# A change to a kernel

A Trainium2 kernel in raw Bass. Each change is traced through the code before it is run; then its result is given, and at the end why.

## The kernel

This version passes the check below. Parts that the changes do not touch are left out, as marked.

~~~python
import numpy as np
import concourse.bass as bass
from concourse import mybir
from contextlib import ExitStack
F32 = mybir.dt.float32
BF16 = mybir.dt.bfloat16
I32 = mybir.dt.int32
U32 = mybir.dt.uint32
ALU = mybir.AluOpType
ACT = mybir.ActivationFunctionType
AX = mybir.AxisListType
ds = bass.ds
STAGES = ("ffn0", "mamba", "ffn0", "ffn1", "attn", "ffn1")
P = 128
D = 128
BATCH, SEQ = 4, 1024
TOK = BATCH * SEQ
NT = TOK // P
# ... lines 19 to 24 left out
ME, MH = 4, 4
ZW, CW = 256, 512
HD = ZW // MH
MEH = ME * MH
NM = ME + MEH
# ... lines 30 to 32 left out
class Signal:
    def __init__(self, nc, ctx, name, unit=1, lead=LEAD):
        self.sem = ctx.enter_context(nc.semaphore(name))
        self.unit = unit
        self.base = self.lead = lead * unit
    def at(self, n):
        return n * self.unit + self.base
    def close(self, total):
        self.base += total * self.unit
# ... lines 42 to 67 left out
def bcast(ap, axis, n):
    shape = list(ap.shape)
    return ap.unsqueeze(axis).to_broadcast(shape[:axis] + [n] + shape[axis:])
# ... lines 71 to 120 left out
def normalised(k, back, router, nr, loads, keep_rows):
# ... lines 122 to 132 left out
    rows = k.xn_rows.rearrange("(p t) d -> p t d", t=NT)
    ps_t, ps_r = k.ps[:, 0:2, :], k.ps[:, 2:4, :]
    k.start()
    with nc.Block() as block:
# ... lines 137 to 173 left out
        def _(sp):
# ... lines 175 to 177 left out
            if keep_rows:
                for g in range(NG):
                    sp.wait_ge(xn_ready.sem, xn_ready.at(g + 1))
                    sp.dma_start(rows[:, g * GRP:(g + 1) * GRP, :], xn[:, g * GRP:(g + 1) * GRP, :]).then_inc(stored.sem, 16)
# ... lines 182 to 238 left out
def take_back(k, dve, g, top, back, returned):
    if not top:
        return
    V = k.nc.vector
# ... lines 243 to 249 left out
    for c in range(top):
        for j in range(GRP):
            t = g * GRP + j
            xt = k.x[:, t * D:(t + 1) * D]
            ins = V.scalar_tensor_tensor(xt, back[:, g, c, j, :], k.gate[:, c, t:t + 1], xt, ALU.mult, ALU.add)
# ... lines 255 to 266 left out
def route(k, top, slots, alone):
# ... lines 268 to 278 left out
    V = nc.vector
    k.start()
    with nc.Block() as block:
        @block.vector
        def _(dve):
            do = Chain(dve, own)
            logit, eq, sel = L3, r3[4], [r3[0], r3[1]]
            for c in range(top):
                do(V.tensor_reduce(k.best[:, c, :], logit, AX.X, ALU.max))
                do(V.tensor_tensor(eq, logit, bcast(k.best[:, c, :], 2, NE), ALU.is_equal))
                do(V.tensor_tensor(eq, eq, bcast(k.falling[:, :], 1, NT), ALU.mult))
                do(V.tensor_reduce(k.small[:, 0:NT], eq, AX.X, ALU.max))
                do(V.tensor_tensor(sel[c], eq, bcast(k.small[:, 0:NT], 2, NE), ALU.is_equal))
                if c + 1 < top:
                    do(V.scalar_tensor_tensor(r3[3], sel[c], -1e30, L3, ALU.mult, ALU.add))
# ... lines 294 to 317 left out
            do(V.tensor_tensor(e3[3], e3[2], bcast(k.e8[:, 2, :], 2, NT), ALU.add))
# ... lines 319 to 326 left out
            do(V.tensor_scalar(k.erow[:, 0:slots], k.iota[:, 0:slots], k.e8[:, 1, 1:2], None, ALU.is_ge))
            for e in range(2, NE):
                do(V.scalar_tensor_tensor(k.erow[:, 0:slots], k.iota[:, 0:slots], k.e8[:, 1, e:e + 1],
                                          k.erow[:, 0:slots], ALU.is_ge, ALU.add))
# ... lines 331 to 368 left out
    V = k.nc.vector
# ... lines 370 to 379 left out
    V, table, own = k.nc.vector, k.ps[:, 6, 0:2 * slots], k.place_own
    do = Chain(dve, own)
# ... lines 382 to 396 left out
def open_table(k, slots):
    k.nc.tensor.matmul(k.ps[:, 6, 0:2 * slots], k.ones_bf[:, :], k.zeros_bf[:, 0:2 * slots], start=True,
                       stop=False, skip_group_check=True)
def place_tensor(k, pe, n, r, slots):
    pe.wait_ge(k.onehot.sem, k.onehot.at(n + 1))
    for j in range(GRP):
        ins = k.nc.tensor.matmul(k.ps[:, 6, 0:2 * slots], k.oh_lane[:, r, j, :], k.oh_slot[:, r, j, 0:2 * slots],
                                 start=False, stop=False, skip_group_check=True)
# ... lines 405 to 410 left out
    h1, h2, py = k.ps[:, 0:2, :], k.ps[:, 2:4, :], k.ps[:, 4:6, :]
# ... lines 412 to 471 left out
def experts(k, top, slots):
# ... lines 473 to 480 left out
    ps_t, py = k.ps[:, 0:2, 0:P], k.ps[:, 6:8, 0:D]
# ... lines 482 to 496 left out
    with nc.Block() as block:
# ... lines 498 to 556 left out
        def _(act):
# ... lines 558 to 560 left out
            def rows(s, q, n):
# ... lines 562 to 575 left out
            def step(at, expert):
                if at(0) and top == 2:
                    weights(*at(0), expert(0))
                if at(0):
                    rows(*at(0))
# ... lines 581 to 587 left out
        def _(dve):
# ... lines 589 to 597 left out
            def bias(s, q, n, e):
                dve.wait_ge(up_done.sem, up_done.at(s + 1))
                V.tensor_tensor(k.hb[:, q, :].rearrange("p (b t) -> p b t", b=FB),
                                h1[:, q, :].rearrange("p (b t) -> p b t", b=FB),
                                bcast(k.b1[:, ds(e * FB, FB)], 2, P), ALU.add).then_inc(biased.sem, 1)
# ... lines 603 to 647 left out
def attend(k, w):
# ... lines 649 to 654 left out
    scored, masked, maxed, expd, turned, pt_ready, mixed, added = (
        k.counter(f"attn_{n}") for n in ("scored", "masked", "max_ready", "exp_done", "probs_turned",
                                        "probsT_ready", "mixed", "added"))
    own = k.counter("attn_vector_step")
    with ExitStack() as stack:
        S = k.scope(stack)
# ... lines 661 to 665 left out
        keep, fill = S("keep", [P, P]), S("fill", [P, P])
# ... lines 667 to 675 left out
        with nc.Block() as block:
            @block.gpsimd
            def _(pool):
                nc.gpsimd.affine_select(out=keep[:, :], in_=k.ones[:, :], compare_op=ALU.is_ge, fill=0.0, base=0,
                                        pattern=[[-1, P]], channel_multiplier=1).then_inc(w_turned.sem, 1)
                pool.wait_ge(w_turned.sem, w_turned.at(1))
                nc.gpsimd.tensor_scalar(fill[:, :], keep[:, :], -1.0, 10000.0 / SCALE, ALU.add, ALU.mult
# ... lines 683 to 705 left out
        with nc.Block() as block:
# ... lines 707 to 732 left out
                    pe.wait_ge(pt_ready.sem, pt_ready.at(n))
                    for c in range(q + 1):
                        ins = nc.tensor.transpose(ps_t[:, c * P:(c + 1) * P], probs[:, r, c * P:(c + 1) * P], k.ident[:, :])
                    ins.then_inc(turned.sem, 1)
                def mix(b, q):
                    n, r = b * QB + q, q % 2
                    pe.wait_ge(pt_ready.sem, pt_ready.at(n + 1))
                    pe.wait_ge(added.sem, added.at(n - 1))
                    for c in range(q + 1):
                        ins = nc.tensor.matmul(ps_o[:, r, :], pT[:, r, c * P:(c + 1) * P],
                                               v[:, ds(b * QB + c, 1), :].rearrange("p a d -> p (a d)"),
                                               start=(c == 0), stop=(c == q))
                    ins.then_inc(mixed.sem, 1)
                def step(at):
                    for stage, d in ((score, 0), (mix, -2), (turn, -1)):
                        if at(d):
                            stage(*at(d))
                weave(pe, BATCH, QB, 1, 2, step)
            @block.scalar
            def _(act):
                def exponential(b, q):
                    n, r, width = b * QB + q, q % 2, (q + 1) * P
                    act.wait_ge(maxed.sem, maxed.at(n + 1))
                    act.wait_ge(turned.sem, turned.at(n - 1))
                    act.wait_ge(added.sem, added.at(n - 1))
                    nc.scalar.activation(probs[:, r, 0:width], ps_s[r][:, 0:width], ACT.Exp, scale=SCALE,
                                         bias=nmax[:, r:r + 1], accum_out=total[:, r:r + 1]).then_inc(expd.sem, 1)
                def copy(b, q):
                    n, r, width = b * QB + q, q % 2, (q + 1) * P
                    act.wait_ge(turned.sem, turned.at(n + 1))
                    act.wait_ge(mixed.sem, mixed.at(n - 1))
                    nc.scalar.copy(pT[:, r, 0:width], ps_t[:, 0:width]).then_inc(pt_ready.sem, 1)
                def step(at):
                    for stage, d in ((exponential, 0), (copy, -1)):
                        if at(d):
                            stage(*at(d))
                weave(act, BATCH, QB, 1, 2, step)
            @block.vector
            def _(dve):
                V = nc.vector
                def maximum(b, q):
                    n, r = b * QB + q, q % 2
                    last = ps_s[r][:, q * P:(q + 1) * P]
                    dve.wait_ge(scored.sem, scored.at(n + 1))
                    V.tensor_tensor(last, last, keep[:, :], ALU.mult).then_inc(own.sem, 1)
                    dve.wait_ge(own.sem, own.at(n * 3 + 1))
                    V.tensor_tensor(last, last, fill[:, :], ALU.add).then_inc(own.sem, 1)
                    dve.wait_ge(own.sem, own.at(n * 3 + 2))
                    V.tensor_reduce(top[:, r:r + 1], ps_s[r][:, 0:(q + 1) * P], AX.X, ALU.max).then_inc(own.sem, 1)
                    dve.wait_ge(own.sem, own.at(n * 3 + 3))
                    dve.wait_ge(expd.sem, expd.at(n - 1))
                    V.tensor_scalar(nmax[:, r:r + 1], top[:, r:r + 1], -SCALE, None, ALU.mult).then_inc(maxed.sem, 1)
                def add(b, q):
                    n, r = b * QB + q, q % 2
                    dve.wait_ge(mixed.sem, mixed.at(n + 1))
                    V.reciprocal(inv[:, r:r + 1], total[:, r:r + 1]).then_inc(masked.sem, 1)
                    dve.wait_ge(masked.sem, masked.at(n + 1))
                    xt = k.x[:, ds(n * D, D)]
                    V.scalar_tensor_tensor(xt, ps_o[:, r, :], inv[:, r:r + 1], xt, ALU.mult, ALU.add
                                           ).then_inc(added.sem, 1)
                def step(at):
                    for stage, d in ((maximum, 0), (add, -2)):
                        if at(d):
                            stage(*at(d))
                weave(dve, BATCH, QB, 1, 2, step)
        n = BATCH * QB
        for s in (scored, masked, maxed, expd, turned, pt_ready, mixed, added, q_ready):
            s.close(n)
        own.close(3 * n)
        w_turned.close(2)
        w_ready.close(2)
        projected.close(2 * NG)
        qk_ready.close(2 * NG)
def mamba(k, w):
    nc = k.nc
    with ExitStack() as stack:
        S = k.scope(stack)
        m = Weights()
        m.win, m.wout, m.nw = S("win", [P, ME, ZW + CW + MH]), S("wout", [P, ME, 2, D]), S("nw", [P, ME * 2])
        m.cw, m.cb = S("cw", [P, ME * 4, TAPS]), S("cb", [P, ME * 4])
# ... lines 813 to 819 stand in the diff
        m.rows = S("rows", [P, NT * P], BF16)
        in_w = w["L0_attn_in_w"]
        loads = [
            (m.win[:, :, :], in_w.rearrange("e d n -> d e n")),
            (m.wout[:, :].rearrange("p e b d -> p (e b) d"), w["L0_attn_out_w"].rearrange("e (b p) d -> p (e b) d", p=P)),
            (m.nw[:, :], w["L0_attn_norm_w"].rearrange("e (b p) -> p (e b)", p=P)),
            (m.cw[:, :, :], w["L0_attn_conv_w"].rearrange("e (b p) k -> p (e b) k", p=P)),
            (m.cb[:, :], w["L0_attn_conv_b"].rearrange("e (b p) -> p (e b)", p=P)),
            (m.dtb[:, :], w["L0_attn_dt_bias"].rearrange("e h -> (e h)").unsqueeze(0).to_broadcast([P, MEH])),
            (m.aneg[:, :], w["L0_attn_A_log"].rearrange("e h -> (e h)").unsqueeze(0).to_broadcast([P, MEH])),
        ]
        by_side = w["L0_attn_D_skip"].rearrange("e (b s) -> s (e b)", s=2)
        for side in range(2):
            loads.append((m.dsk[side * HD:(side + 1) * HD, :], by_side[side].unsqueeze(0).to_broadcast([HD, ME * 2])))
        prepare(k, k.mw[:, :], NM, loads, False)
        with ExitStack() as inner:
            mamba_scalars(k, m, k.scope(inner))
        with ExitStack() as inner:
            mamba_units(k, m, k.scope(inner))
class Weights:
    pass
# ... lines 841 to 846 stand in the diff
    parts_ready, rows_turned, rows_copied = (k.counter(f"scalars_{n}") for n in ("parts_ready", "rows_turned", "rows_copied"))
    consts, own, to_act, acted, a_ready, summed = (
        k.counter(f"scalars_{n}") for n in ("constants", "vector_step", "to_scalar", "scalar_step", "a_ready", "summed"))
    lg = k.logits[:, 0:NT * NM].rearrange("p (t n) -> p t n", n=NM)
    by_head = lambda t: t[:, :].rearrange("p (t n) -> p t n", n=MEH)
    ps_acs, ps_tot = k.ps[:, 0, :], k.ps[:, 1, :]
    k.start()
    with nc.Block() as block:
        @block.gpsimd
        def _(pool):
            G = nc.gpsimd
            do = Chain(pool, consts)
# ... lines 859 to 869 stand in the diff
                pq = m.pickQ[:, :, :].rearrange("p e (h l) -> p e h l", h=MH)
                do(G.affine_select(out=pq, in_=pq, compare_op=ALU.not_equal, fill=1.0, base=-MEH * (3 + part),
                                   pattern=[[-MH, ME], [-1, MH], [0, P]], channel_multiplier=1))
        @block.vector
        def _(dve):
            V = nc.vector
            do = Chain(dve, own)
            def on_scalar(step):
# ... lines 878 to 884 stand in the diff
            do(V.scalar_tensor_tensor(av[:, :], v[:, :], -1.0, v[:, :], ALU.mult, ALU.max))
            on_scalar(3)
            do(V.tensor_reduce(sm[:, :], rout, AX.X, ALU.add))
            do(V.reciprocal(sm[:, :], sm[:, :]))
            do(V.tensor_tensor(rout, rout, bcast(sm[:, :], 2, ME), ALU.mult))
            do(V.tensor_scalar(av[:, :], u[:, :], 1.0, None, ALU.add))
            on_scalar(4)
            do(V.tensor_scalar(av[:, :], av[:, :], -1.0, None, ALU.add))
            do(V.tensor_scalar(z0[:, :], av[:, :], 0.0, None, ALU.is_equal))
            do(V.tensor_add(av[:, :], av[:, :], z0[:, :]))
            do(V.reciprocal(av[:, :], av[:, :]))
            do(V.tensor_mul(dt[:, :], dt[:, :], av[:, :]))
            do(V.tensor_add(dt[:, :], dt[:, :], z0[:, :]))
            do(V.tensor_mul(dt[:, :], dt[:, :], u[:, :]))
            do(V.scalar_tensor_tensor(dt[:, :], v[:, :], 0.0, dt[:, :], ALU.max, ALU.add))
            do(V.tensor_scalar(u[:, :], dt[:, :], 1e-19, None, ALU.max))
            V.scalar_tensor_tensor(by_head(v), by_head(dt), -1.0, bcast(m.aneg[:, :], 1, NT), ALU.mult, ALU.mult
                                   ).then_inc(a_ready.sem, 1)
            on_scalar(5)
            dve.wait_ge(summed.sem, summed.at(1))
            acs = dt
            do(V.tensor_copy(acs[:, :], ps_acs))
            do(V.tensor_sub(q[:, :], q[:, :], acs[:, :]))
            do(V.tensor_tensor(av[:, :], q[:, :], ps_tot, ALU.add))
            on_scalar(8)
            for t in (m.ea, m.cd):
                first = t[:, :].rearrange("p (b c n) -> p b c n", b=BATCH, n=MEH)[:, :, 0, :]
                do(V.memset(first, 0.0))
            for src, first in ((acs, 0), (q, 3)):
                for part in range(3):
                    out = parts[:, :, (first + part) * MEH:(first + part + 1) * MEH]
                    do(V.tensor_copy(out, by_head(src)))
                    if part < 2:
                        do(V.tensor_tensor(by_head(src), by_head(src), out, ALU.subtract))
            dve.sem_inc(parts_ready.sem, 1)
            do(V.tensor_scalar(m.cw[:, :, :], m.cw[:, :, :], 0.5, None, ALU.mult))
            do(V.tensor_scalar(m.cb[:, :], m.cb[:, :], 0.5, None, ALU.mult))
            do(V.tensor_scalar(m.rout[:, :], m.rout[:, :], 0.5, None, ALU.mult))
            for e in range(ME):
                for b in range(2):
                    do(V.tensor_scalar(m.wout[:, e, b, :], m.wout[:, e, b, :], m.nw[:, e * 2 + b:e * 2 + b + 1],
                                       None, ALU.mult))
# ... lines 927 to 933 stand in the diff
            act.wait_ge(to_act.sem, to_act.at(1))
            do(nc.scalar.activation(m.rout[:, :], m.rout[:, :], ACT.Exp))
            do(nc.scalar.activation(u[:, :], av[:, :], ACT.Exp, scale=-1.0))
            do(nc.scalar.activation(m.aneg[:, :], m.aneg[:, :], ACT.Exp))
            act.wait_ge(to_act.sem, to_act.at(2))
            do(nc.scalar.activation(dt[:, :], av[:, :], ACT.Ln))
            act.wait_ge(to_act.sem, to_act.at(3))
            do(nc.scalar.activation(q[:, :], u[:, :], ACT.Ln))
            act.wait_ge(to_act.sem, to_act.at(4))
            do(nc.scalar.activation(m.wst[:, :], av[:, :], ACT.Exp))
            do(nc.scalar.activation(m.ea[:, :], dt[:, :], ACT.Exp))
            do(nc.scalar.activation(m.cd[:, :], ps_tot, ACT.Exp))
            with act.Fori(0, NG // 2) as i:
                for r in range(2):
                    g = i * 2 + r
                    act.wait_ge(rows_turned.sem, rows_turned.at(g + 1))
                    nc.scalar.copy(m.rows[:, ds(g * GRP * P, GRP * P)], k.ps[:, 2 + r, :]).then_inc(rows_copied.sem, 1)
            act.wait_ge(rows_copied.sem, rows_copied.at(NG))
        @block.tensor
        def _(pe):
            pe.wait_ge(consts.sem, consts.at(1))
# ... lines 955 to 961 stand in the diff
                    g = i * 2 + r
                    pe.wait_ge(rows_copied.sem, rows_copied.at(g - 1))
                    k.settle(pe)
                    for j in range(GRP):
                        ins = nc.tensor.matmul(k.ps[:, 2 + r, j * P:(j + 1) * P],
                                               parts[:, ds(g * GRP + j, 1), :].rearrange("p a n -> p (a n)"),
                                               m.identb[:, :], start=True, stop=True)
                    ins.then_inc(rows_turned.sem, 1)
    parts_ready.close(1)
# ... lines 971 to 977 stand in the diff
    summed.close(1)
def mamba_units(k, m, S):
    nc = k.nc
    NJ = SEQ // P
    NP = BATCH * ME
    NU, NB = NP * NJ, CW // P
# ... lines 984 to 998 stand in the diff
    gown, init = k.counter("batch_gain_step"), k.counter("group_init")
    piece = k.ps[:, 0:2, :].rearrange("p b n -> p (b n)")
    bankZ, bankX, bankL, bankY, bankS, bankYT = (k.ps[:, i, :] for i in range(2, 8))
    bankCB, bankO = bankX[:, 3 * P:4 * P], bankYT[:, ZW:ZW + D]
    heads = lambda t: t.rearrange("p (h d) -> p h d", h=MH)
    third = k.xn[:, :, :].rearrange("p (b j) d -> p b (j d)", b=NB)
    def channels(pas, blk):
        return third[:, blk, :] if pas % 3 == 2 else xbc[:, pas % 3, blk, :]
    def inc(ins, sig):
        ins.then_inc(sig.sem, 1)
    def wait(eng, sig, n):
        if n > 0:
            eng.wait_ge(sig.sem, sig.at(n))
    def unit(u):
        pas, j = divmod(u, NJ)
        seq, e = divmod(pas, ME)
        return pas, e, j, seq * NJ + j
    def piece_of(t, lag):
        first = t - lag + PIECE
        n = first // 2
        return n if first % 2 == 0 and 0 <= n < NP * NB else None
    steps = range(-PIECE, NU + CLOSE + 1)
    ok = lambda u: 0 <= u < NU
    k.start()
    with nc.Block() as block:
        @block.tensor
        def _(pe):
            def project(n):
                pas, blk = divmod(n, NB)
                seq, e = divmod(pas, ME)
                wait(pe, a["conv"], n)
                for half in range(2):
                    ins = nc.tensor.matmul(piece[:, half * 512:(half + 1) * 512],
                                           m.win[:, e, ZW + blk * P:ZW + (blk + 1) * P],
                                           k.xnT[:, seq * SEQ + half * 512:seq * SEQ + (half + 1) * 512],
                                           start=True, stop=True)
                inc(ins, a["proj"])
            def z_unit(u):
                _, e, _, tile = unit(u)
                wait(pe, b["z_gate"], u)
                inc(nc.tensor.matmul(bankZ[:, 0:ZW], k.xnT[:, tile * P:(tile + 1) * P], m.win[:, e, 0:ZW],
                                     start=True, stop=True), b["z"])
            def open_unit(u):
                pas, e, j, tile = unit(u)
                cols = slice(j * P, (j + 1) * P)
# ... lines 1044 to 1050 stand in the diff
                    ins = nc.tensor.transpose(bankX[:, blk * P:(blk + 1) * P], channels(pas, blk)[:, cols], k.ident[:, :])
# ... lines 1052 to 1060 stand in the diff
                inc(ins, b["exponent"])
            def mix_unit(u):
                pas, e, j, _ = unit(u)
                r, cols = u % 2, slice(j * P, (j + 1) * P)
                wait(pe, b["XB"], u + 1)
                wait(pe, b["Xw"], u + 1)
                wait(pe, b["state"], u)
                inc(nc.tensor.matmul(bankS[:, 0:ZW], XB[:, r, ZW:ZW + P], Xw[:, r, :], start=True, stop=True), b["s"])
                wait(pe, b["t2"], u)
                nc.tensor.matmul(bankY[:, ZW:2 * ZW], channels(pas, 3)[:, cols], state[:, e, :], start=True, stop=True)
                for h in range(MH):
                    hd = slice(h * HD, (h + 1) * HD)
                    if h % 2 == 0:
                        blk = h // 2
                        nc.tensor.matmul(bankY[:, blk * P:(blk + 1) * P], channels(pas, blk)[:, cols],
                                         m.diagD[:, e * 2 + blk, :], start=True, stop=False, skip_group_check=True)
                    if h == 0:
                        wait(pe, b["M"], u + 1)
                    ins = nc.tensor.matmul(bankY[:, hd], M[:, r, h * P:(h + 1) * P], XB[:, r, hd], start=False, stop=True,
                                           skip_group_check=True)
                inc(ins, b["y"])
            def turn_unit(u):
                wait(pe, b["y2"], u + 1)
                wait(pe, b["added"], u)
                for blk in range(2):
                    ins = nc.tensor.transpose(bankYT[:, blk * P:(blk + 1) * P], y2[:, u % 8, blk * P:(blk + 1) * P],
                                              k.ident[:, :])
                inc(ins, b["yT_turned"])
            def out_unit(u):
                _, e, _, _ = unit(u)
                wait(pe, b["yT"], u + 1)
                for blk in range(2):
                    ins = nc.tensor.matmul(bankO, yT[:, u % 2, blk * P:(blk + 1) * P],
                                           m.wout[:, e, blk, :], start=(blk == 0), stop=(blk == 1))
                inc(ins, b["out"])
            wait(pe, init, 1)
            for t in steps:
                if ok(t + ZLEAD):
                    z_unit(t + ZLEAD)
                if ok(t + OPEN):
                    open_unit(t + OPEN)
                if ok(t - CLOSE):
                    turn_unit(t - CLOSE)
                if ok(t):
                    mix_unit(t)
                if ok(t - CLOSE):
                    out_unit(t - CLOSE)
                if piece_of(t, 0) is not None:
                    project(piece_of(t, 0))
        @block.scalar
        def _(act):
            A = nc.scalar
            def begin(n):
                e, blk = n // NB % ME, n % NB
                c = e * NB + blk
                wait(act, a["proj"], n + 1)
                wait(act, a["silu"], n - 1)
                inc(A.activation(cv[:, n % 2, :], piece[:, :], ACT.Identity, scale=m.cw[:, c, TAPS - 1:TAPS],
                                 bias=m.cb[:, c:c + 1]), a["started"])
            def tanh_piece(n):
                wait(act, a["conv"], n + 1)
                wait(act, a["silu"], n)
                inc(A.activation(th[:, :], cv[:, n % 2, :], ACT.Tanh), a["tanh"])
            def z_unit(u):
                wait(act, b["z"], u + 1)
                wait(act, b["y2"], u - 7)
                inc(A.activation(sz[:, u % 8, :], bankZ[:, 0:ZW], ACT.Tanh, scale=0.5), b["z_tanh"])
            def open_unit(u):
                r = u % 2
                wait(act, b["x_turned"], u + 1)
                wait(act, b["y"], u - 1)
                inc(A.copy(XB[:, r, :], bankX[:, 0:ZW + P]), b["XB"])
                wait(act, b["exponent"], u + 1)
                wait(act, b["M"], u - 1)
                inc(A.activation(L[:, r, :], bankL, ACT.Exp), b["L"])
            def square(u):
                wait(act, b["y2"], u + 1)
                wait(act, b["squared"], u)
                wait(act, gain_ready, u // GRP - 1)
                inc(A.activation(sq[:, :], y2[:, u % 8, :], ACT.Square, scale=0.5 * float(ZW) ** -0.5,
                                 accum_out=ss[:, u // GRP % 2, u % GRP:u % GRP + 1]), b["squared"])
            def close_unit(u):
                wait(act, b["yT_turned"], u + 1)
                wait(act, b["out"], u - 1)
                inc(A.copy(yT[:, u % 2, :], bankYT[:, 0:ZW]), b["yT"])
            A.activation(k.spare[:, 1:2], k.zero[:, 0:1], ACT.Exp)
            for t in steps:
                if piece_of(t, 1) is not None:
                    begin(piece_of(t, 1))
                if ok(t + ZLEAD):
                    z_unit(t + ZLEAD)
                if ok(t + OPEN):
                    open_unit(t + OPEN)
                if ok(t - CLOSE):
                    close_unit(t - CLOSE)
                if piece_of(t, 2) is not None:
                    tanh_piece(piece_of(t, 2))
                if ok(t - 1):
                    square(t - 1)
        @block.vector
        def _(dve):
            V = nc.vector
            def tap(n, i):
                e, blk = n // NB % ME, n % NB
                c = e * NB + blk
                if i == 0:
                    wait(dve, a["started"], n + 1)
                else:
                    wait(dve, tap_done, 2 * n + i)
                back = TAPS - 1 - i
                out = cv[:, n % 2, back:SEQ]
                inc(V.scalar_tensor_tensor(out, piece[:, 0:SEQ - back], m.cw[:, c, i:i + 1], out, ALU.mult, ALU.add),
                    tap_done if i < 2 else a["conv"])
            def twice_sigmoid(n):
                wait(dve, a["tanh"], n + 1)
                inc(V.tensor_scalar(th[:, :], th[:, :], 1.0, None, ALU.add), a["sigmoid"])
            def gate(u):
# ... lines 1178 to 1189 stand in the diff
                wait(dve, b["carried"], u + 1)
                wait(dve, b["y"], u + 1)
                inc(V.tensor_tensor(state[:, e, :], bankS[:, 0:ZW], carried[:, u % 2, :], ALU.add), b["state"])
            def decayed(u):
                _, e, _, tile = unit(u)
                c = tile * MEH + e * MH
                wait(dve, b["t2"], u)
                inc(V.tensor_tensor(heads(t1[:, :]), heads(bankY[:, ZW:2 * ZW]), bcast(m.ea[:, c:c + MH], 2, HD), ALU.mult),
                    t1_done)
            def summed(u):
                wait(dve, t1_done, u + 1)
                wait(dve, b["y2"], u - 1)
                inc(V.tensor_tensor(t2[:, u % 2, :], t1[:, :], bankY[:, 0:ZW], ALU.add), b["t2"])
            def add(u):
                _, _, _, tile = unit(u)
                wait(dve, b["out"], u + 1)
                wait(dve, gain_ready, u // GRP + 1)
                xt = k.x[:, tile * D:(tile + 1) * D]
                inc(V.scalar_tensor_tensor(xt, bankO, gain[:, u // GRP % 2, u % GRP:u % GRP + 1], xt, ALU.mult, ALU.add), b["added"])
            inc(V.memset(state[:, :, :], 0.0), init)
            wait(dve, init, 1)
            for t in steps:
                if piece_of(t, 2) is not None:
                    tap(piece_of(t, 2), 2)
# ... lines 1214 to 1219 stand in the diff
                if ok(t):
                    next_state(t)
                    decayed(t)
                if ok(t):
                    summed(t)
                if ok(t - CLOSE):
                    add(t - CLOSE)
                if piece_of(t, 1) is not None:
                    tap(piece_of(t, 1), 1)
                if piece_of(t, 2) is not None:
                    twice_sigmoid(piece_of(t, 2))
        @block.gpsimd
        def _(pool):
            G = nc.gpsimd
            def silu_piece(n):
                pas, blk = divmod(n, NB)
                wait(pool, a["sigmoid"], n + 1)
                wait(pool, b["y"], (pas - 2) * NJ)
                inc(G.tensor_tensor(channels(pas, blk), th[:, :], cv[:, n % 2, :], ALU.mult), a["silu"])
            def weigh(u):
                _, e, _, tile = unit(u)
                c, r = tile * MEH + e * MH, u % 2
                wait(pool, b["XB"], u + 1)
                wait(pool, b["s"], u - 1)
                inc(G.tensor_tensor(heads(Xw[:, r, :]), heads(XB[:, r, 0:ZW]), bcast(m.wst[:, c:c + MH], 2, HD), ALU.mult),
                    b["Xw"])
            def carry(u):
                _, e, _, tile = unit(u)
                c = tile * MEH + e * MH
                wait(pool, b["state"], u)
                inc(G.tensor_tensor(heads(carried[:, u % 2, :]), heads(state[:, e, :]), bcast(m.cd[:, c:c + MH], 2, HD),
                                    ALU.mult), b["carried"])
            def gated(u):
                wait(pool, b["t2"], u + 1)
                wait(pool, b["z_gate"], u + 1)
                wait(pool, b["yT_turned"], u - 7)
                wait(pool, b["squared"], u - 7)
                inc(G.tensor_tensor(y2[:, u % 8, :], t2[:, u % 2, :], sz[:, u % 8, :], ALU.mult), b["y2"])
            def normalise(n):
                r = n % 2
                _, e, _, tile = unit(n * GRP)
                rout = m.rout[:, :].rearrange("p (t e) -> p t e", e=ME)[:, tile:tile + GRP, e]
                wait(pool, b["squared"], (n + 1) * GRP)
                wait(pool, b["added"], (n - 1) * GRP)
                inc(G.tensor_tensor(rs[:, r, :], ss[:, r, :], k.eps[:, 0:GRP], ALU.add), gown)
                wait(pool, gown, n * 2 + 1)
                inc(G.tensor_tensor(rs[:, r, :], rs[:, r, :], k.minus_half[:, 0:GRP], ALU.pow), gown)
                wait(pool, gown, n * 2 + 2)
                inc(G.tensor_tensor(gain[:, r, :], rs[:, r, :], rout, ALU.mult), gain_ready)
            wait(pool, init, 1)
            for t in steps:
                if ok(t):
                    carry(t)
                if ok(t + OPEN):
                    weigh(t + OPEN)
                if ok(t):
                    gated(t)
                if t % GRP == 1 and 0 <= (t - 5) // GRP < NQ:
                    normalise((t - 5) // GRP)
                if piece_of(t, 3) is not None:
                    silu_piece(piece_of(t, 3))
    for s in a.values():
        s.close(NP * NB)
    for s in b.values():
        s.close(NU)
    tap_done.close(NP * NB * 2)
    t1_done.close(NU)
    gain_ready.close(NQ)
    gown.close(NQ * 2)
    init.close(1)
def setup(k, w):
    nc = k.nc
    k.counter("settled")
    loads, made, own = k.counter("setup_loads", 16), k.counter("setup_made"), k.counter("setup_step")
    S = k.sb
    k.x, k.xnT = S("x", [P, NT * D]), S("xnT", [P, TOK])
    k.xn = S("xn", [P, NT, D])
    k.stat, k.mv, k.rstd = S("stat", [P, 2, GRP, 6]), S("mv", [P, 2, GRP, 2]), S("rstd", [P, 2, GRP])
    k.logits = S("logits", [P, NT * NM])
    k.ident, k.ones, k.zero = S("ident", [P, P]), S("ones", [P, P]), S("zero", [P, 1])
    k.ones_bf, k.zeros_bf, k.before = S("ones_bf", [P, P], BF16), S("zeros_bf", [P, 2 * SLOTS2], BF16), S("before", [P, P], BF16)
# ... lines 1301 to 1315 left out
    k.ps = k.ctx.enter_context(nc.psum_tensor("ps", [P, 8, 512], F32))
    k.xn_rows = nc.dram_tensor("xn_rows", [TOK, D], F32, kind="Internal").ap()
# ... lines 1318 to 1327 left out
    with nc.Block() as block:
# ... lines 1329 to 1334 left out
        def _(pool):
            G = nc.gpsimd
            do = Chain(pool, made)
            do(G.memset(k.ones[:, :], 1.0))
            do(G.affine_select(out=k.ident[:, :], in_=k.ones[:, :], compare_op=ALU.is_equal, fill=0.0, base=0,
                               pattern=[[1, P]], channel_multiplier=-1))
            do(G.affine_select(out=k.before[:, :], in_=k.ones[:, :], compare_op=ALU.is_gt, fill=0.0, base=0,
                               pattern=[[1, P]], channel_multiplier=-1))
            do(G.memset(k.zero[:, :], 0.0))
            do(G.memset(k.minus_half[:, :], -0.5))
            do(G.memset(k.eps[:, :], EPS))
            do(G.iota(k.iota[:, :], pattern=[[1, P]], base=0, channel_multiplier=0, allow_small_or_imprecise_dtypes=True))
            do(G.tensor_copy(k.iota_bf[:, :], k.iota[:, :]))
            for top in (1, 2):
                do(G.iota(k.lane[:, top - 1:top], pattern=[[1, 1]], base=0, channel_multiplier=NT * top,
                          allow_small_or_imprecise_dtypes=True))
                do(G.iota(k.nobody[:, top - 1, :], pattern=[[P, SLOTS2]], base=TOK * top + 1, channel_multiplier=1,
                          allow_small_or_imprecise_dtypes=True))
            do(G.iota(k.tile_of[:, :], pattern=[[1, 2 * NT]], base=1, channel_multiplier=0, allow_small_or_imprecise_dtypes=True))
            do(G.iota(k.falling[:, :], pattern=[[-1, NE]], base=NE, channel_multiplier=0, allow_small_or_imprecise_dtypes=True))
# ... lines 1355 to 1395 left out
        S = k.scope(stack)
# ... lines 1397 to 1412 left out
def ffn1(k, w):
    nc = k.nc
    done = k.counter("router_biased")
    with ExitStack() as stack:
        S = k.scope(stack)
# ... lines 1418 to 1429 left out
        with nc.Block() as block:
            @block.vector
            def _(dve):
                l3 = k.logits[:, 0:NT * NE].rearrange("p (t e) -> p t e", e=NE)
                nc.vector.tensor_tensor(l3, l3, bcast(k.bg[:, :], 1, NT), ALU.add).then_inc(done.sem, 1)
# ... lines 1435 to 1459 left out
~~~

## The check

Each version is built for the chip and then run in the instruction-level simulator with its race detector on. The run must end, and the outputs must be finite and agree with the reference within bounds. A version can fail by a data race, a semaphore race, a deadlock, NaN or inf, wrong values, a read of memory that it has not written, or a refusal by the build. The simulator fills memory that was never written with NaN and refuses most reads of bytes that still belong to an earlier tile.

## Change 1, to the kernel above

~~~diff
--- before.py
+++ after.py
@@ -813,7 +813,6 @@
         m.dtb, m.aneg = (S(n, [P, MEH]) for n in ("dtb", "aneg"))
         m.dsk, m.diagD = S("dsk", [P, ME * 2]), S("diagD", [P, ME * 2, P])
         m.tri, m.identb = S("tri", [P, P]), S("identb", [P, P], BF16)
-        m.future = S("future", [P, MH, P], BF16)
         m.pickA, m.pickQ = S("pickA", [P, MEH, P], BF16), S("pickQ", [P, ME, MH * P], BF16)
         m.rout = S("rout", [P, NT * ME])
         m.wst, m.ea, m.cd, m.q = (S(n, [P, NT * MEH]) for n in ("wst", "ea", "cd", "q"))
@@ -841,6 +840,7 @@
 def mamba_scalars(k, m, S):
     nc = k.nc
     N = NT * MEH
+    QUADS = 6 * MEH
     v, av, u, dt, z0 = (S(n, [P, N]) for n in ("v", "av", "u", "dt", "z0"))
     q = m.q
     mx, sm, parts = S("mx", [P, NT]), S("sm", [P, NT]), S("parts", [P, NT, P], BF16)
@@ -859,11 +859,16 @@
             do(G.affine_select(out=m.tri[:, :], in_=k.ones[:, :], compare_op=ALU.is_ge, fill=0.0, base=0,
                                pattern=[[1, P]], channel_multiplier=-1))
             do(G.tensor_copy(m.identb[:, :], k.ident[:, :]))
-            do(G.memset(m.future[:, :, :], 0.0))
-            do(G.affine_select(out=m.future[:, :, :], in_=m.future[:, :, :], compare_op=ALU.is_ge, fill=-1e30,
-                               base=0, pattern=[[0, MH], [1, P]], channel_multiplier=-1))
             do(G.memset(m.pickA[:, :, :], 0.0))
             do(G.memset(m.pickQ[:, :, :], 0.0))
+            do(G.memset(parts[:, :, QUADS:], 1.0))
+            do(G.affine_select(out=parts[:, :, QUADS:], in_=parts[:, :, QUADS:], compare_op=ALU.is_ge, fill=0.0, base=0,
+                               pattern=[[0, NT], [-4, P - QUADS]], channel_multiplier=1))
+            do(G.affine_select(out=parts[:, :, QUADS:], in_=parts[:, :, QUADS:], compare_op=ALU.is_ge, fill=0.0, base=3,
+                               pattern=[[0, NT], [4, P - QUADS]], channel_multiplier=-1))
+            do(G.affine_select(out=m.pickQ[:, :, :].rearrange("p e (h l) -> p (e h) l", h=MH),
+                               in_=m.pickQ[:, :, :].rearrange("p e (h l) -> p (e h) l", h=MH), compare_op=ALU.is_ge,
+                               fill=-1e30, base=4 * QUADS, pattern=[[0, MEH], [1, P]], channel_multiplier=-4))
             for part in range(3):
                 do(G.affine_select(out=m.pickA[:, :, :], in_=m.pickA[:, :, :], compare_op=ALU.not_equal, fill=1.0,
                                    base=-MEH * part, pattern=[[-1, MEH], [0, P]], channel_multiplier=1))
@@ -878,7 +883,6 @@
                 dve.sem_inc(to_act.sem, 1)
                 dve.wait_ge(acted.sem, acted.at(step))
             rout = m.rout[:, :].rearrange("p (t e) -> p t e", e=ME)
-            do(V.memset(parts[:, :, :], 0.0))
             do(V.tensor_reduce(mx[:, :], lg[:, :, 0:ME], AX.X, ALU.max))
             do(V.tensor_tensor(rout, lg[:, :, 0:ME], bcast(mx[:, :], 2, ME), ALU.subtract))
             do(V.tensor_tensor(by_head(v), lg[:, :, ME:NM], bcast(m.dtb[:, :], 1, NT), ALU.add))
@@ -927,7 +931,7 @@
             for n in range(ME * 2):
                 do(V.tensor_scalar(m.diagD[:, n, :], k.ident[:, :], m.dsk[:, n:n + 1], None, ALU.mult))
             k.scalar_steps = do.n
-            dve.wait_ge(consts.sem, consts.at(12))
+            dve.wait_ge(consts.sem, consts.at(14))
         @block.scalar
         def _(act):
             do = Chain(act, acted)
@@ -955,7 +959,7 @@
             pe.wait_ge(a_ready.sem, a_ready.at(1))
             nc.tensor.matmul(ps_acs, m.tri[:, :], v[:, :], start=True, stop=True)
             nc.tensor.matmul(ps_tot, k.ones[:, :], v[:, :], start=True, stop=True).then_inc(summed.sem, 1)
-            pe.wait_ge(consts.sem, consts.at(2))
+            pe.wait_ge(consts.sem, consts.at(7))
             pe.wait_ge(parts_ready.sem, parts_ready.at(1))
             with pe.Fori(0, NG // 2) as i:
                 for r in range(2):
@@ -971,7 +975,7 @@
     rows_turned.close(NG)
     rows_copied.close(NG)
     own.close(k.scalar_steps)
-    consts.close(12)
+    consts.close(14)
     to_act.close(4)
     acted.close(8)
     a_ready.close(1)
@@ -984,15 +988,17 @@
     NQ = NU // GRP
     OPEN, ZLEAD, CLOSE = 1, 4, 6
     PIECE = 13
+    LARGE = 3e38
     cv, th = S("cv", [P, 2, SEQ]), S("th", [P, SEQ])
     xbc, sz = S("xbc", [P, 2, NB, SEQ]), S("sz", [P, 8, ZW])
     state, carried = S("state", [P, ME, ZW]), S("carried", [P, 2, ZW])
     XB, L, M, Xw = S("XB", [P, 2, ZW + P]), S("L", [P, 2, MH * P]), S("M", [P, 2, MH * P]), S("Xw", [P, 2, ZW])
     t1, t2, y2, yT, sq = S("t1", [P, ZW]), S("t2", [P, 2, ZW]), S("y2", [P, 8, ZW]), S("yT", [P, 2, ZW]), S("sq", [P, ZW])
+    past = S("past", [P, P])
     ss, rs, gain = S("ss", [P, 2, GRP]), S("rs", [P, 2, GRP]), S("gain", [P, 2, GRP])
     names = ("proj", "started", "conv", "tanh", "sigmoid", "silu")
     a = {n: k.counter(f"piece_{n}") for n in names}
-    names = ("z", "z_tanh", "z_gate", "x_turned", "cb", "exponent", "XB", "L", "M", "Xw", "y", "s", "carried", "state",
+    names = ("z", "z_tanh", "z_gate", "x_turned", "cb", "exponent", "XB", "masked", "L", "M", "Xw", "y", "s", "carried", "state",
              "t2", "y2", "squared", "yT_turned", "yT", "out", "added")
     b = {n: k.counter(f"unit_{n}") for n in names}
     tap_done, t1_done, gain_ready = k.counter("piece_tap"), k.counter("unit_t1"), k.counter("batch_gain")
@@ -1044,7 +1050,7 @@
                 if j == 0:
                     wait(pe, a["silu"], pas * NB + 4)
                 wait(pe, b["XB"], u)
-                wait(pe, b["M"], u)
+                wait(pe, b["masked"], u)
                 inc(nc.tensor.matmul(bankCB, channels(pas, 2)[:, cols], channels(pas, 3)[:, cols], start=True, stop=True),
                     b["cb"])
                 for blk in range(3):
@@ -1052,9 +1058,7 @@
                 inc(ins, b["x_turned"])
                 wait(pe, b["L"], u)
                 rows = m.rows[:, tile * P:(tile + 1) * P]
-                nc.tensor.matmul(bankL, m.identb[:, :], m.future[:, :, :].rearrange("p h l -> p (h l)"),
-                                 start=True, stop=False, skip_group_check=True)
-                nc.tensor.matmul(bankL, rows, m.pickQ[:, e, :], start=False, stop=False, skip_group_check=True)
+                nc.tensor.matmul(bankL, rows, m.pickQ[:, e, :], start=True, stop=False, skip_group_check=True)
                 for h in range(MH):
                     ins = nc.tensor.matmul(bankL[:, h * P:(h + 1) * P], m.pickA[:, e * MH + h, :], rows,
                                            start=False, stop=(h == MH - 1), skip_group_check=True)
@@ -1178,12 +1182,17 @@
                 wait(dve, b["z_tanh"], u + 1)
                 inc(V.scalar_tensor_tensor(sz[:, u % 8, :], sz[:, u % 8, :], 1.0, bankZ[:, 0:ZW], ALU.add, ALU.mult),
                     b["z_gate"])
+            def mask(u):
+                wait(dve, b["cb"], u + 1)
+                wait(dve, b["M"], u)
+                inc(V.tensor_tensor(past[:, :], bankCB, m.tri[:, :], ALU.mult), b["masked"])
             def matrices(u):
                 r = u % 2
                 wait(dve, b["L"], u + 1)
-                wait(dve, b["cb"], u + 1)
+                wait(dve, b["masked"], u + 1)
                 wait(dve, b["y"], u - 1)
-                inc(V.tensor_tensor(heads(M[:, r, :]), heads(L[:, r, :]), bcast(bankCB, 1, MH), ALU.mult), b["M"])
+                inc(V.scalar_tensor_tensor(heads(M[:, r, :]), heads(L[:, r, :]), LARGE, bcast(past[:, :], 1, MH),
+                                           ALU.min, ALU.mult), b["M"])
             def next_state(u):
                 _, e, _, _ = unit(u)
                 wait(dve, b["s"], u + 1)
@@ -1214,6 +1223,7 @@
                 if ok(t + ZLEAD):
                     gate(t + ZLEAD)
                 if ok(t + OPEN):
+                    mask(t + OPEN)
                     matrices(t + OPEN)
                 if piece_of(t, 1) is not None:
                     tap(piece_of(t, 1), 0)
~~~

### Trace

1. Hunks in order.
- 813: drops `m.future`.
- 841: `QUADS = 6 * MEH` = 96.
- 859: GpSimd drops two `future` steps; adds a memset and two selects on `parts[:, :, 96:]` (bf16, [128, 32, 32]) and one select on `pickQ`; counter `consts`.
- 878: drops the VectorE memset of `parts`.
- 927, 955, 971: `consts.at(14)`, `consts.at(7)`, `consts.close(14)`.
- 984: `LARGE`, tile `past` [128, 128] fp32, counter `masked`.
- 1044: the `bankCB` matmul waits on `masked` instead of `M`.
- 1052: drops the `future` matmul; the `pickQ` matmul into `bankL` takes `start=True`.
- 1178, 1214: new `mask(u)`; `matrices` becomes a `scalar_tensor_tensor` over `L` and `past`.

2. Count of `consts`. Old chain: tri, identb, two `future`, two memsets, six selects = 12, as the old constant says. New chain: tri 1, identb 2, pickA 3, pickQ 4, `parts` memset 5, selects 6 and 7, `pickQ` select 8, six selects 9 to 14. So 14 agrees, and `consts.at(7)` is the last write of `parts[:, :, 96:]`, before the TensorE read. `Chain` is left out; its use here is taken as one increment per `do`.

3. Is `parts` fully written without the VectorE memset? The copies write `(first + part) * MEH` for first + part = 0..5, columns 0..95. GpSimd writes 96..127. The two ranges are disjoint per tile, and both are waited for: `consts.at(7)` and `parts_ready.at(1)`. The removed `do` counted only in `k.scalar_steps = do.n`, which follows by itself. No unwritten byte remains.

4. Values in `parts[:, :, 96:]`. The convention comes from `m.tri`: `-p + l >= 0` keeps the input. First select: p − 4i >= 0. Second: 3 − p + 4i >= 0. So column 96 + i is 1 for p in 4i..4i+3. After the matmul with `identb`, `rows[96 + i, s]` = 1 when s // 4 = i; i runs 0..31 over 128 tokens.

5. The `pickQ` select keeps 0 where 384 − 4p + l >= 0. For p <= 96 this always holds, so rows 0..95 stay zero and the later selects fill rows 48..95 undisturbed. For p = 96 + i the fill −1e30 lands where l < 4i. Row 127: l < 124. `pickA` has ones only in rows below 48, zeros in 96..127, so the new rows add nothing there.

6. `bankL[s, (h, l)]` = q[s, h] + acs[l, h] − 1e30 where l < 4·(s // 4). The old mask covered all l < s. Unmasked future pairs remain inside a group of four: s = 7, l = 4, 5, 6. There the exponent is ln dt[s] − acs[s] + acs[l] with l < s, which equals ln dt[s] plus the sum of up to three terms dt·A, positive, since `v` = −dt·exp(A_log).

7. Can that exponent overflow? `A.activation(L[:, r, :], bankL, ACT.Exp)` gives inf in fp32 above about 88.7. Three terms of dt·A must then average about 30. `setup_inputs` is left out, so the sizes of `A_log` and `dt_bias` cannot be formed. If inf arises, `ALU.min` with 3e38 clamps it and `past` is 0 there, so `M` is 0·3e38 = 0, finite. An inf would still stand in `L` on the way; whether it occurs rests on unseen inputs. For kept pairs l >= s, the exponent is unchanged, the min is idle, and `M` = L·CB as before. 3e38 lies below the fp32 maximum 3.4e38.

8. `past` = `bankCB` × `m.tri`, with `tri[s, l]` = 1 for l >= s: the same condition as the old `future` select (−p + l >= 0). Operands: one PSUM input in `mask`; in `matrices` two SBUF inputs both from partition 0, shapes [128, 4, 128], an immediate scalar. The broadcast operand `bcast(past[:, :], 1, MH)` has three dims, like the broadcast `m.aneg` operand of the `scalar_tensor_tensor` in `mamba_scalars`; partitions come from dim 0 only.

9. `start=True` on the `pickQ` matmul: it covers all 512 columns and 128 partitions of bank 4, clears the bits, overwrites and sets them; the four `pickA` matmuls then add. The Trainium skill, PSUM — Partial Sum Buffer, states this rule for the first matmul of a group. The removed matmul carried no wait; `wait(pe, b["L"], u)` stays.

10. `past` hazards. Write in `mask(u)` waits `b["M"] >= u`, so `matrices(u−1)` has finished reading. u = 0: no wait, first write. `matrices(u)` waits `masked >= u + 1`. u = 127: waits 127 and 128, totals closed by `s.close(NU)` over `b.values()`, which includes `masked`. `m.tri` was written in the earlier block, waited for at `consts.at(14)`.

11. Overwrite of `bankCB`: the matmul for u waits `masked >= u`, so `mask(u−1)`, now its only reader, is complete. The old `M` wait also held back what follows on TensorE: `bankL` is guarded by `b["L"]`, `bankX[:, 0:384]` by `b["XB"]`. `M[:, r]` reuse is guarded on VectorE by `b["y"]`; `L[:, r]` reuse by `wait(act, b["M"], u - 1)`. Those survive.

12. Bank 3 holds both `bankCB` (columns 384..511) and the three transposes (columns 0..383). The same skill page warns that two engines in one bank and quadrant collide even at different columns, reads included. Old order: the VectorE read of `bankCB` sat behind `wait(dve, b["L"], u + 1)`. On ScalarE, `L` follows `wait(act, b["x_turned"], u + 1)` and the `XB` copy, with `exponent` after the transposes. So the read came after the transposes completed.

13. New order: `mask(u)` waits only `cb >= u + 1` and `M >= u`. `cb` rises at the completion of the `bankCB` matmul; the three transposes into bank 3 follow at once on TensorE with no wait. Trip u = 0 (t = −1): VectorE has run `gate(3)`, waiting on `z_tanh`, whose matmul precedes `open_unit(0)`, and possibly `tap(…, 2)`, on `project`, also earlier. Nothing ties `mask(0)` to `x_turned` or `XB`. The VectorE read of bank 3 is thus unordered with the TensorE transposes and with `A.copy(XB[:, r, :], bankX[:, 0:ZW + P])`. This holds for every u, first at u = 0.

14. Deadlock: `mask(u)` needs `cb(u)`, which needs `mask(u−1)` and `XB(u−1)`, all earlier; no cycle forms. Space: `future` frees 1024 bytes, `past` takes 512.

15. Weighing. Counts, values and byte-level hazards close. The overflow of step 7 is possible only, and clamped. The unordered pair on bank 3 in step 13 exists on every schedule from the first unit: a VectorE read beside TensorE writes and a ScalarE read in one bank. The bytes are disjoint, so the finding rests on the detector treating PSUM by bank, which the failure list includes. The forecast is a PSUM bank conflict reported as a data race.

Verdict before the run: it fails with a data race (chance of passing: 40 in 100).

### Result

The version failed with a data race.

~~~text
PsumBankConflict: PSUM bank conflict (core 0): DVE READ(ps) and the earlier PE WRITE(ps) both use PSUM bank 3, partitions 0-31, and nothing orders them: the earlier instruction is PE instruction #916 and engine DVE is only synchronized with PE instructions through #913.
Prior Instruction I-3377 :  PE Matmult out=[dt.float32@ps_set+1792:[[4096, 128], [1, 128]]] in=[dt.float32@ident_set:[[128, 128], [1, 128]], dt.float32@xbc_5_set+2048:[[8192, 128], [1, 128]]] start_tensor_calc=True stop_tensor_calc=True is_transpose=True tile_size=(128, 128) tile_position=(0, 0)  update:S[unit_x_turned]++1
Current Instruction I-10369 : DVE TensorTensor wait:S[unit_cb]>=5 out=[dt.float32@past_5_set:[[128, 128], [1, 128]]] in=[dt.float32@ps_set+1920:[[4096, 128], [1, 128]], dt.float32@tri_2_set:[[128, 128], [1, 128]]] op=AluOpType.mult  update:S[unit_masked]++1
~~~

## Trying a fix

Step 13 found this. The `PE WRITE(ps)` at 1792 is its third transpose; the `DVE READ(ps)` at 1920 is `bankCB`, both in bank 3. The `unit_cb` wait covers PE only through #913, not #916. `XB` covers the transposes and the ScalarE read; `x_turned` only the former.

~~~diff
--- before.py
+++ after.py
@@ -1185,4 +1185,5 @@
             def mask(u):
                 wait(dve, b["cb"], u + 1)
+                wait(dve, b["XB"], u + 1)
                 wait(dve, b["M"], u)
                 inc(V.tensor_tensor(past[:, :], bankCB, m.tri[:, :], ALU.mult), b["masked"])
~~~

The `XB` copy waits for `x_turned`, so `mask(u)` now follows both other users of bank 3; the next `bankCB` write waits for `masked`. No cycle is added: `matrices(u)` comes next and already waits for `L(u)`, which follows `XB(u)` on ScalarE. No count or space changes. What remains is a value fault hidden by the early stop, chiefly overflow in `L`. Chance of passing: 86 in 100.

The patched version passed the check.

The run confirms that the added wait on `XB` closes the reported conflict and that no second fault shows; the patched version was not run on a chip. The patch cures the fault for both pairs of step 13. It gives up the overlap of `mask(u)` with the unit's transposes and `XB` copy, and the `cb` wait beside it is now implied.

## Why change 1 failed

The deciding rule is that two engines must not access one PSUM bank and quadrant at the same time, even at disjoint columns. It comes from the Trainium skill, PSUM — Partial Sum Buffer. Before the change, the read of `bankCB` stood in `matrices` behind `wait(dve, b["L"], u + 1)`. The fault could show on a chip: an overlap in time raises `PSUM_COLLISION`, and colliding reads mostly return wrong data (not run on a chip).

The trace in hindsight. Step 13 decided it, on the bank layout and rule of step 12. One remark of step 15 is unsupported: the printed failure list names a data race but says nothing of PSUM being treated by bank. The first result settles that doubt: the detector reports a bank and its partitions although the columns are disjoint. The patched version keeps the exponent of step 7, and no inf in `L` failed the check for these inputs. Step 2 rested on the left-out `Chain`, step 7 on the left-out `setup_inputs`, step 8 on a like operand elsewhere; the build accepted that operand.

To carry over. When a PSUM access moves to a place with fewer or other waits, list every access by other engines to the same bank and quadrant, disjoint columns and reads included, and check that the waits still order each one before or after the moved access.
